# A change to a kernel

A Trainium2 kernel in raw Bass for eight cores. Each change is traced through the code before it is run; then its result is given, and at the end why.

## The inputs

From the reference program:

~~~python
kernel_name = 'mk_recurrent_d1_jaxref_1024_746985'
def setup_inputs(seed: int = 0):
    np.random.seed(seed)
    _w = jnp.asarray
    def _L0_attn_setup():
        import jax, jax.numpy as jnp
        import numpy as np
        N, B, C = (288, 64, 1024)
        H = 16
        P_PER_TASK = 4
        NUM_TASKS = 7
        def _prompt_mask(n, p, num_tasks, dtype):
            P = (num_tasks + 1) * p
            r = jnp.arange(n)[:, None]
            c = jnp.arange(n)[None, :]
            blocked = (c < P) & ~((r < P) & (r >= c // p * p))
            return jnp.where(blocked, -jnp.inf, 0.0).astype(dtype)
        key = jax.random.key(seed)
        k1, k2, k3 = jax.random.split(key, 3)
        x = jax.random.normal(k1, (N, B, C), dtype=jnp.float32)
        Wqkv = jax.random.normal(k2, (3 * C, C), dtype=jnp.float32) * 0.02
        bqkv = jnp.zeros((3 * C,), dtype=jnp.float32)
        Wproj = jax.random.normal(k3, (C, C), dtype=jnp.float32) * 0.02
        bproj = jnp.zeros((C,), dtype=jnp.float32)
        return {'x': x, 'Wqkv': Wqkv, 'bqkv': bqkv, 'Wproj': Wproj, 'bproj': bproj}
    _L0_attn_in = _L0_attn_setup()
    def _L0_ffn_setup():
        import jax, jax.numpy as jnp
        import numpy as np
        B, S, D_IN, D_OUT, N_COMP = (4, 2048, 1024, 1024, 8)
        key = jax.random.key(seed)
        kx, ksw, kcw = jax.random.split(key, 3)
        sel_lim = (6.0 / (D_IN + D_OUT * N_COMP)) ** 0.5
        comp_lim = (6.0 / (D_OUT + D_IN)) ** 0.5
        return {'x': jax.random.normal(kx, (B, S, D_IN), dtype=jnp.float32), 'sel_w': jax.random.uniform(ksw, (D_OUT * N_COMP, D_IN), minval=-sel_lim, maxval=sel_lim, dtype=jnp.float32), 'sel_b': jnp.zeros((D_OUT * N_COMP,), dtype=jnp.float32), 'comp_w': jax.random.uniform(kcw, (N_COMP, D_OUT, D_IN), minval=-comp_lim, maxval=comp_lim, dtype=jnp.float32), 'comp_b': jnp.zeros((N_COMP, D_OUT), dtype=jnp.float32)}
    _L0_ffn_in = _L0_ffn_setup()
    _d = {
        "L0_attn_x": _L0_attn_in["x"],
        "L0_attn_Wqkv": _L0_attn_in["Wqkv"],
        "L0_attn_bqkv": _L0_attn_in["bqkv"],
        "L0_attn_Wproj": _L0_attn_in["Wproj"],
        "L0_attn_bproj": _L0_attn_in["bproj"],
        "L0_ffn_sel_w": _L0_ffn_in["sel_w"],
        "L0_ffn_sel_b": _L0_ffn_in["sel_b"],
        "L0_ffn_comp_w": _L0_ffn_in["comp_w"],
        "L0_ffn_comp_b": _L0_ffn_in["comp_b"],
    }
    _x0 = _d["L0_attn_x"]
    _d["L0_attn_x"] = jax.random.normal(jax.random.fold_in(jax.random.key(seed), 1), (4, 4096, 1024), dtype=_x0.dtype)
    del _x0
    return _d
~~~

## The kernel

This version passes the check below.

~~~python
import numpy as np
from contextlib import ExitStack
import concourse.bass as bass
import concourse.mybir as mybir
from concourse.bass_utils import run_bass_kernel_spmd
F32 = mybir.dt.float32
BF16 = mybir.dt.bfloat16
U16 = mybir.dt.uint16
AF = mybir.ActivationFunctionType
ALU = mybir.AluOpType
AX = mybir.AxisListType
NCORES = 8
NSEQ = 4
IBC = 512
NT = 16
CM = 1024
KC = 8
NC = 8
HD = 64
SCALE = float(HD) ** -0.5
NCOMP = 8
NXT = 7
NRING = 8
NQKV = 96
NH = 128
NPIECE = 24 + 2 * 64 + 8
def half_of(h):
    return h // 16, (h // 2) % 8, h % 2
def cmp_steps(h):
    oc, w, half = half_of(h)
    return oc * 14 + (w - 1) * 2 + half + 1
def av_unit(h):
    j = (h - 6) // 3
    return j if h >= 6 and h % 3 == 0 and j < 32 else None
def proj_after(h):
    if h == NH - 1:
        return [5, 6, 7]
    return [(h - 107) // 4] if h >= 107 and (h - 107) % 4 == 0 else []
def group_order():
    groups = []
    for h in range(NH):
        groups += [("s", h), ("c", h)]
        for oc in proj_after(h):
            groups += [("p", 2 * oc), ("p", 2 * oc + 1)]
    return groups
def piece_order():
    pieces = [("q", i) for i in range(24)]
    for kind, at in group_order():
        if at % 2 == 0:
            pieces.append((kind, at // 2))
    return pieces
GROUPS = group_order()
PIECES = piece_order()
GROUP_AT = {g: i for i, g in enumerate(GROUPS)}
PIECE_AT = {g: i for i, g in enumerate(PIECES)}
def gate_at(h):
    g = h - 18
    if g < 0 or g % 16 > 1:
        return None
    return g // 16, g % 16
def qkv_unit(c, comp, tb):
    if c < 2:
        return tb * 6 + c * 3 + comp
    return 24 + (c - 2) * 12 + comp * 4 + tb
def build_program():
    nc = bass.Bass("TRN2", target_bir_lowering=False)
    x_h = nc.dram_tensor("x", [NSEQ, IBC, CM], F32, kind="ExternalInput").ap()
    w_h = nc.dram_tensor("w", [NPIECE, 128, 1024], F32, kind="ExternalInput").ap()
    xf_h = nc.dram_tensor("xf", [NC, 128, 2048], F32, kind="ExternalInput").ap()
    bt_h = nc.dram_tensor("btab", [128, 160], F32, kind="ExternalInput").ap()
    aw_h = nc.dram_tensor("awgt", [2, 2, 16, NSEQ, IBC], BF16, kind="Internal").ap()
    out_h = nc.dram_tensor("out", [NC, 128, 2048], F32, kind="ExternalOutput").ap()
    es0 = ExitStack()
    es_q = ExitStack()
    es_g = ExitStack()
    es_x = ExitStack()
    es_r = ExitStack()
    def sb(es, name, shape, dt):
        return es.enter_context(nc.sbuf_tensor(name, shape, dt))
    xnT = sb(es0, "xnT", [128, KC, 2048], BF16)
    ring = sb(es0, "ring", [128, NRING, KC, 128], BF16)
    Mx = sb(es0, "Mx", [128, 2, 1024], F32)
    Cb = sb(es0, "Cb", [128, 2, 1024], BF16)
    mask = sb(es0, "mask", [128, 2, 1024], U16)
    Aw = sb(es0, "Aw", [128, 1024], BF16)
    smd = sb(es0, "smd", [128, 1024], F32)
    smm = sb(es0, "smm", [128, 256], F32)
    smz = sb(es0, "smz", [128, 256], F32)
    smr = sb(es0, "smr", [128, 256], F32)
    abuf = sb(es0, "abuf", [128, 2, 2048], BF16)
    P2 = sb(es0, "P2", [128, 2048], BF16)
    T1 = sb(es0, "T1", [128, 1024], F32)
    ident = sb(es0, "ident", [128, 128], BF16)
    Zr = sb(es0, "Zr", [128, 62], BF16)
    bt = sb(es0, "bt", [128, 160], F32)
    eps_t = sb(es0, "eps_t", [128, 1], F32)
    bn6 = sb(es0, "bn6", [128, 2, 12], F32)
    mv = sb(es0, "mv", [128, NT, 2], F32)
    std = sb(es0, "std", [128, NT], F32)
    rstd = sb(es0, "rstd", [128, NT], F32)
    nmr = sb(es0, "nmr", [128, NT], F32)
    vA = sb(es0, "vA", [128, NC + 1, 2048], BF16)
    vT = vA[:, 1:NC + 1, :]
    attnT = vA[:, 0:NC, :]
    qk = sb(es_q, "qk", [128, 3, 2, 2048], BF16)
    prod = sb(es_q, "prod", [128, 2, 2048], BF16)
    es_q.close()
    Fg = sb(es_g, "Fg", [128, NC, 2, 1024], BF16)
    xt = sb(es_x, "xt", [128, NXT, CM], F32)
    xnb = sb(es_x, "xnb", [128, 2, CM], BF16)
    es_x.close()
    xre = sb(es_r, "xre", [128, 8, 1024], F32)
    es_r.close()
    es_g.close()
    outs = abuf[:].rearrange("p a f -> p (a f)").bitcast(F32).rearrange("p (a f) -> p a f", a=2)
    psum = [es0.enter_context(nc.psum_tensor(f"slot{i}", [128, 1024], F32)) for i in range(3)]
    aux = es0.enter_context(nc.psum_tensor("aux", [128, 1024], F32))
    def qkv_bank(u):
        return psum[(u % 6) // 2][:, (u % 2) * 512:(u % 2) * 512 + 512]
    def slot(kind, at):
        return psum[GROUP_AT[kind, at] % 3]
    def aux_bank(i):
        return aux[:, (i % 2) * 512:(i % 2) * 512 + 512]
    def sem(name):
        return es0.enter_context(nc.semaphore(name))
    const_ok = sem("const_ok")
    aw_out = sem("aw_out")
    ab_in = [sem("ab_in0"), sem("ab_in1")]
    bt_in = sem("bt_in")
    x_in = [sem(f"x_in{i}") for i in range(NXT)]
    stat_ok = sem("stat_ok")
    var_ok = sem("var_ok")
    std_ok = sem("std_ok")
    rsq_ok = sem("rsq_ok")
    rs_ok = sem("rs_ok")
    xn_ok = sem("xn_ok")
    tr_pe = sem("tr_pe")
    tr_out = sem("tr_out")
    w_in = [sem(f"w_in{i}") for i in range(NRING)]
    qkv_pe = sem("qkv_pe")
    qkv_out = sem("qkv_out")
    prod_ok = sem("prod_ok")
    sc_pe = sem("sc_pe")
    sm_step = sem("sm_step")
    dif_ok = sem("dif_ok")
    exp_ok = sem("exp_ok")
    a_ok = sem("a_ok")
    s_pe = sem("s_pe")
    c_pe = sem("c_pe")
    s0_out = sem("s0_out")
    c_out = sem("c_out")
    mask_ok = sem("mask_ok")
    max_ok = sem("max_ok")
    cp_ok = sem("cp_ok")
    p2_ok = sem("p2_ok")
    t1_ok = sem("t1_ok")
    av_ok = sem("av_ok")
    xr_in = [sem(f"xr_in{i}") for i in range(8)]
    fg_ok = sem("fg_ok")
    proj_pe = sem("proj_pe")
    gate_ok = sem("gate_ok")
    out_ok = sem("out_ok")
    o_done = [sem("o_done0"), sem("o_done1")]
    def rows_of(t):
        return t // 4, slice((t % 4) * 128, (t % 4) * 128 + 128)
    def sync_program(e):
        for t in range(NT):
            nn, rows = rows_of(t)
            if t >= NXT:
                e.wait_ge(xn_ok, t - NXT + 1)
            e.dma_start(out=xt[:, t % NXT, :], in_=x_h[nn, rows, :]).then_inc(x_in[t % NXT], 16)
            if t == 3:
                e.dma_start(out=bt[:], in_=bt_h).then_inc(bt_in, 16)
        e.wait_ge(tr_pe, NT)
        for p in range(8):
            load_rows(e, p)
        e.wait_ge(a_ok, 1)
        for bq in range(4):
            for n2 in range(2):
                e.dma_start(out=aw_h[n2, :, :, :, bq * 128:bq * 128 + 128].rearrange("a h m b -> (a h) m b"),
                            in_=Aw[bq * 32:bq * 32 + 32, n2 * 512:n2 * 512 + 512].rearrange("p (m b) -> p m b", m=NSEQ)
                            ).then_inc(aw_out, 16)
        e.wait_ge(aw_out, 128)
        for j in range(32):
            c, n = j // 4, j % 4
            if j >= 2:
                e.wait_ge(p2_ok, j - 1)
            for hh in range(2):
                e.dma_start(out=abuf[hh * 64:hh * 64 + 64, j % 2, :],
                            in_=aw_h[n // 2, n % 2, 2 * c + hh].rearrange("m b -> (m b)").unsqueeze(0).broadcast_to(
                                (64, 2048))).then_inc(ab_in[j % 2], 16)
        for p in range(14):
            store_rows(e, p)
            if p < 8:
                load_rows(e, p + 8)
        store_rows(e, 14)
        store_rows(e, 15)
        e.wait_ge(o_done[0], 16 * 8)
        e.wait_ge(o_done[1], 16 * 8)
    def load_rows(e, p):
        e.dma_start(out=xre[:, p % 8, :],
                    in_=xf_h[p // 2, :, (p % 2) * 1024:(p % 2) * 1024 + 1024]).then_inc(xr_in[p % 8], 16)
    def store_rows(e, p):
        e.wait_ge(out_ok, p + 1)
        e.dma_start(out=out_h[p // 2, :, (p % 2) * 1024:(p % 2) * 1024 + 1024],
                    in_=outs[:, p % 2, :]).then_inc(o_done[p % 2], 16)
    def tensor_program(e):
        def weight(i):
            return ring[:, i % NRING]
        def weight_wait(i):
            e.wait_ge(w_in[i % NRING], 16 * (i // NRING + 1))
        def tile_transposes(t):
            e.wait_ge(xn_ok, t + 1)
            if t >= 2:
                e.wait_ge(tr_out, t - 1)
            bank = aux_bank(t).bitcast(BF16)
            for k in range(KC):
                tr = e.transpose(bank[:, k * 128:(k + 1) * 128], xnb[:, t % 2, k * 128:(k + 1) * 128], ident[:])
            tr.then_inc(tr_pe, 1)
        def qkv_matmuls(c, comp, tb):
            u, i = qkv_unit(c, comp, tb), c * 3 + comp
            if u >= 6:
                e.wait_ge(qkv_out, u - 5)
            for k in range(KC):
                mm = e.matmul(qkv_bank(u), weight(i)[:, k, :], xnT[:, k, tb * 512:(tb + 1) * 512],
                              start=(k == 0), stop=(k == KC - 1))
            mm.then_inc(qkv_pe, 1)
        def score_matmuls(j):
            c, n = j // 4, j % 4
            e.wait_ge(prod_ok, j + 1)
            pj = prod[:, j % 2, :].rearrange("p (m b) -> p m b", m=NSEQ)
            row = (n % 2) * 16 + 2 * c
            for bq in range(4):
                mm = e.matmul(aux[bq * 32:bq * 32 + 32, (n // 2) * 512:(n // 2) * 512 + 512],
                              Zr[:, 30 - row:62 - row], pj[:, :, bq * 128:bq * 128 + 128],
                              start=(c == 0 and n % 2 == 0), stop=(c == NC - 1 and n % 2 == 1))
            mm.then_inc(sc_pe, 1)
        def slot_wait(kind, at):
            g = GROUP_AT[kind, at] - 3
            if g < 0:
                return
            kind, at = GROUPS[g]
            if kind == "c":
                e.wait_ge(c_out, at + 1)
            elif kind == "p":
                e.wait_ge(gate_ok, at + 1)
            elif half_of(at)[1] == 0:
                e.wait_ge(s0_out, half_of(at)[0] * 2 + at % 2 + 1)
            else:
                e.wait_ge(max_ok, cmp_steps(at))
        def half_matmuls(kind, at, rows):
            i = PIECE_AT[kind, at // 2]
            if at % 2 == 0:
                weight_wait(i)
            slot_wait(kind, at)
            ps = slot(kind, at)
            for q in range(2):
                tok = (at % 2) * 1024 + q * 512
                for k in range(KC):
                    mm = e.matmul(ps[:, q * 512:(q + 1) * 512], weight(i)[:, k, :], rows[:, k, tok:tok + 512],
                                  start=(k == 0), stop=(k == KC - 1))
            return mm
        e.wait_ge(const_ok, 6)
        for t in range(4):
            tile_transposes(t)
        for tb in range(4):
            e.wait_ge(tr_out, 4 * tb + 4)
            for i in range(6):
                if tb == 0:
                    weight_wait(i)
                qkv_matmuls(i // 3, i % 3, tb)
                if tb < 3 and i in (1, 2, 4, 5):
                    tile_transposes(4 * tb + 4 + (1, 2, 4, 5).index(i))
        for c in range(2, NC):
            for comp in range(3):
                weight_wait(c * 3 + comp)
                for tb in range(4):
                    qkv_matmuls(c, comp, tb)
                    at = comp * 4 + tb
                    if c == 2 and at % 3 == 2:
                        score_matmuls(2 * (at // 3))
                        score_matmuls(2 * (at // 3) + 1)
                    elif at % 3 == 2:
                        score_matmuls((c - 1) * 4 + at // 3)
        e.wait_ge(qkv_out, NQKV)
        for h in range(NH):
            half_matmuls("s", h, xnT).then_inc(s_pe, 1)
            if h == 0:
                score_matmuls(28)
                score_matmuls(29)
            half_matmuls("c", h, xnT).then_inc(c_pe, 1)
            if h == 0:
                score_matmuls(30)
                score_matmuls(31)
            for oc in proj_after(h):
                if oc == 0:
                    e.wait_ge(av_ok, 32)
                for half in range(2):
                    half_matmuls("p", 2 * oc + half, attnT).then_inc(proj_pe, 1)
    def scalar_program(e):
        def square_root(t):
            e.wait_ge(var_ok, t + 1)
            e.activation(std[:, t:t + 1], mv[:, t, 1:2], AF.Sqrt, bias=eps_t[:]).then_inc(std_ok, 1)
        def normalize(t):
            e.wait_ge(rs_ok, t + 1)
            if t >= 2:
                e.wait_ge(tr_pe, t - 1)
            e.activation(xnb[:, t % 2, :], xt[:, t % NXT, :], AF.Identity, scale=rstd[:, t:t + 1],
                         bias=nmr[:, t:t + 1]).then_inc(xn_ok, 1)
        def qkv_evict(c, comp, tb):
            u = qkv_unit(c, comp, tb)
            e.wait_ge(qkv_pe, u + 1)
            if comp < 2 and c >= 3:
                e.wait_ge(prod_ok, (c - 2) * 4)
            dst = vT[:, c, tb * 512:(tb + 1) * 512] if comp == 2 else qk[:, c % 3, comp, tb * 512:(tb + 1) * 512]
            e.activation(dst, qkv_bank(u), AF.Identity, bias=bt[:, c * 3 + comp:c * 3 + comp + 1]).then_inc(qkv_out, 1)
        def ffn_evict(h):
            oc, w, half = half_of(h)
            if w == 0:
                e.wait_ge(s_pe, h + 1)
                if oc:
                    e.wait_ge(max_ok, cmp_steps(h - 2))
                col = 24 + oc * 8
                e.activation(Mx[:, half, :], slot("s", h)[:], AF.Identity,
                             bias=bt[:, col:col + 1]).then_inc(s0_out, 1)
                dst = Fg[:, oc, half, :]
            else:
                if cmp_steps(h) > 2:
                    e.wait_ge(cp_ok, cmp_steps(h) - 2)
                dst = Cb[:, cmp_steps(h) % 2, :]
            e.wait_ge(c_pe, h + 1)
            col = 88 + oc * 8 + w
            e.activation(dst, slot("c", h)[:], AF.Identity, bias=bt[:, col:col + 1]).then_inc(c_out, 1)
        def gate(oc, half):
            e.wait_ge(cp_ok, oc * 14 + 12 + half + 1)
            e.activation(Fg[:, oc, half, :], Fg[:, oc, half, :], AF.Silu).then_inc(fg_ok, 1)
        e.wait_ge(const_ok, 6)
        square_root(0)
        for t in range(4):
            square_root(t + 1)
            normalize(t)
        e.wait_ge(bt_in, 16)
        for tb in range(4):
            for i in range(6):
                if tb < 3 and i in (0, 1, 3, 4):
                    t = 4 * tb + 4 + (0, 1, 3, 4).index(i)
                    if t + 1 < NT:
                        square_root(t + 1)
                    normalize(t)
                qkv_evict(i // 3, i % 3, tb)
        for c in range(2, NC):
            for comp in range(3):
                for tb in range(4):
                    qkv_evict(c, comp, tb)
        for h in range(NH):
            ffn_evict(h)
            if h == 1:
                e.wait_ge(dif_ok, 1)
                e.activation(smd[:], smd[:], AF.Exp, scale=SCALE).then_inc(exp_ok, 1)
            if gate_at(h):
                gate(*gate_at(h))
        gate(7, 0)
        gate(7, 1)
    def vector_program(e):
        def statistics(t):
            b = bn6[:, t % 2, :]
            e.wait_ge(x_in[t % NXT], 16 * (t // NXT + 1))
            if t >= 2:
                e.wait_ge(var_ok, t - 1)
            e.bn_stats(b[:, 0:6], xt[:, t % NXT, 0:512]).then_inc(stat_ok, 1)
            e.bn_stats(b[:, 6:12], xt[:, t % NXT, 512:1024]).then_inc(stat_ok, 1)
            e.wait_ge(stat_ok, 2 * t + 2)
            e.bn_aggr(mv[:, t, :], b).then_inc(var_ok, 1)
        def inverse_root(t):
            e.wait_ge(std_ok, t + 1)
            e.reciprocal(rstd[:, t:t + 1], std[:, t:t + 1]).then_inc(rsq_ok, 1)
            e.wait_ge(rsq_ok, t + 1)
            e.scalar_tensor_tensor(out=nmr[:, t:t + 1], in0=mv[:, t, 0:1], scalar=-1.0, in1=rstd[:, t:t + 1],
                                   op0=ALU.mult, op1=ALU.mult).then_inc(rs_ok, 1)
        def tile_evict(t):
            e.wait_ge(tr_pe, t + 1)
            e.tensor_copy(out=xnT[:, :, t * 128:(t + 1) * 128],
                          in_=aux_bank(t).bitcast(BF16).rearrange("p (k b) -> p k b", k=KC)).then_inc(tr_out, 1)
        def products(j):
            c, n = j // 4, j % 4
            e.wait_ge(qkv_out, qkv_unit(c, 1, 3) + 1)
            if j >= 2:
                e.wait_ge(sc_pe, j - 1)
            q_n = qk[:, c % 3, 0, n * 512:(n + 1) * 512].unsqueeze(1).broadcast_to((128, NSEQ, 512))
            e.tensor_tensor(out=prod[:, j % 2, :].rearrange("p (m b) -> p m b", m=NSEQ),
                            in0=qk[:, c % 3, 1, :].rearrange("p (m b) -> p m b", m=NSEQ),
                            in1=q_n, op=ALU.mult).then_inc(prod_ok, 1)
        def by_m(tile):
            return tile[:].rearrange("p (a m b) -> p a m b", a=2, m=NSEQ)
        def by_b(tile):
            return tile[:].rearrange("p (a m b) -> p a b m", a=2, m=NSEQ)
        def over_m(tile):
            return tile[:].rearrange("p (a b) -> p a b", a=2).unsqueeze(2).broadcast_to((128, 2, NSEQ, 128))
        def softmax_head():
            e.wait_ge(sc_pe, 32)
            e.tensor_reduce(out=smm[:], in_=by_b(aux), axis=AX.X, op=ALU.max).then_inc(sm_step, 1)
            e.wait_ge(sm_step, 1)
            e.tensor_tensor(out=by_m(smd), in0=by_m(aux), in1=over_m(smm), op=ALU.subtract).then_inc(dif_ok, 1)
        def softmax_tail():
            e.wait_ge(exp_ok, 1)
            e.tensor_reduce(out=smz[:], in_=by_b(smd), axis=AX.X, op=ALU.add).then_inc(sm_step, 1)
            e.wait_ge(sm_step, 2)
            e.reciprocal(smr[:], smz[:]).then_inc(sm_step, 1)
            e.wait_ge(sm_step, 3)
            e.tensor_tensor(out=by_m(Aw), in0=by_m(smd), in1=over_m(smr), op=ALU.mult).then_inc(a_ok, 1)
        def compare(h):
            oc, w, half = half_of(h)
            n = cmp_steps(h)
            ps = slot("s", h)
            col = 24 + oc * 8 + w
            e.wait_ge(s_pe, h + 1)
            if w == 1:
                e.wait_ge(s0_out, oc * 2 + half + 1)
            else:
                e.wait_ge(max_ok, n - 2)
            if n > 2:
                e.wait_ge(cp_ok, n - 2)
            e.scalar_tensor_tensor(out=mask[:, n % 2, :], in0=ps[:], scalar=bt[:, col:col + 1], in1=Mx[:, half, :],
                                   op0=ALU.add, op1=ALU.is_gt).then_inc(mask_ok, 1)
            e.wait_ge(mask_ok, n)
            e.scalar_tensor_tensor(out=Mx[:, half, :], in0=ps[:], scalar=bt[:, col:col + 1], in1=Mx[:, half, :],
                                   op0=ALU.add, op1=ALU.max).then_inc(max_ok, 1)
        def choose(h):
            oc, w, half = half_of(h)
            n = cmp_steps(h)
            e.wait_ge(c_out, h + 1)
            e.wait_ge(mask_ok, n)
            if n > 2:
                e.wait_ge(cp_ok, n - 2)
            e.copy_predicated(out=Fg[:, oc, half, :], mask=mask[:, n % 2, :],
                              data=Cb[:, n % 2, :]).then_inc(cp_ok, 1)
        def weigh_values(j):
            c, n = j // 4, j % 4
            e.wait_ge(ab_in[j % 2], 32 * (j // 2 + 1))
            if j:
                e.wait_ge(t1_ok, j)
            e.tensor_tensor(out=P2[:], in0=abuf[:, j % 2, :], in1=vT[:, c, :], op=ALU.mult).then_inc(p2_ok, 1)
            e.wait_ge(p2_ok, j + 1)
            if j:
                e.wait_ge(av_ok, j)
            e.tensor_tensor(out=T1[:], in0=P2[:, 0:1024], in1=P2[:, 1024:2048], op=ALU.add).then_inc(t1_ok, 1)
            e.wait_ge(t1_ok, j + 1)
            e.tensor_tensor(out=attnT[:, c, n * 512:(n + 1) * 512], in0=T1[:, 0:512], in1=T1[:, 512:1024],
                            op=ALU.add).then_inc(av_ok, 1)
        def epilogue(p):
            oc, half = p // 2, p % 2
            if p >= 2:
                e.wait_ge(o_done[p % 2], 16 * (p // 2))
            e.wait_ge(proj_pe, p + 1)
            e.wait_ge(fg_ok, p + 1)
            e.scalar_tensor_tensor(out=outs[:, p % 2, :], in0=slot("p", p)[:], scalar=bt[:, 152 + oc:153 + oc],
                                   in1=Fg[:, oc, half, :], op0=ALU.add, op1=ALU.mult).then_inc(gate_ok, 1)
            e.wait_ge(gate_ok, p + 1)
            e.wait_ge(xr_in[p % 8], 16 * (p // 8 + 1))
            e.tensor_tensor(out=outs[:, p % 2, :], in0=outs[:, p % 2, :], in1=xre[:, p % 8, :],
                            op=ALU.add).then_inc(out_ok, 1)
        for step in range(NT + 3):
            if step < NT:
                statistics(step)
            if 1 <= step <= NT:
                inverse_root(step - 1)
            if step >= 3:
                tile_evict(step - 3)
        e.wait_ge(bt_in, 16)
        for j in range(32):
            products(j)
        softmax_head()
        softmax_tail()
        for h in range(NH):
            oc, w, half = half_of(h)
            if w:
                compare(h)
            if av_unit(h) is not None:
                weigh_values(av_unit(h))
            if w:
                choose(h)
            for oc in proj_after(h):
                epilogue(2 * oc)
                epilogue(2 * oc + 1)
    def gpsimd_program(e):
        e.memset(eps_t[:], 1e-5).then_inc(const_ok, 1)
        e.memset(ident[:], 0.0).then_inc(const_ok, 1)
        e.memset(Zr[:], 0.0).then_inc(const_ok, 1)
        e.wait_ge(const_ok, 3)
        e.affine_select(out=ident[:], in_=ident[:], compare_op=ALU.not_equal, fill=1.0, base=0,
                        pattern=[[-1, 128]], channel_multiplier=1).then_inc(const_ok, 1)
        e.wait_ge(const_ok, 4)
        e.memset(Zr[0:64, 30:31], 1.0).then_inc(const_ok, 1)
        e.wait_ge(const_ok, 5)
        e.memset(Zr[64:128, 31:32], 1.0).then_inc(const_ok, 1)
        e.wait_ge(x_in[2], 16)
        for i in range(NPIECE):
            if i >= NRING:
                j = i - NRING
                if j < 24:
                    e.wait_ge(qkv_pe, qkv_unit(j // 3, j % 3, 3) + 1)
                else:
                    kind, at = PIECES[j]
                    e.wait_ge({"s": s_pe, "c": c_pe, "p": proj_pe}[kind], 2 * at + 2)
            e.dma_start(out=ring[:, i % NRING].rearrange("p k o -> p (k o)"),
                        in_=w_h[i]).then_inc(w_in[i % NRING], 16)
    with nc.Block() as block:
        block.sync(sync_program)
        block.tensor(tensor_program)
        block.scalar(scalar_program)
        block.vector(vector_program)
        block.gpsimd(gpsimd_program)
    es0.close()
    return nc
def _prep_inputs(L0_attn_x, L0_attn_Wqkv, L0_attn_bqkv, L0_attn_Wproj,
                 L0_attn_bproj, L0_ffn_sel_w, L0_ffn_sel_b, L0_ffn_comp_w,
                 L0_ffn_comp_b):
    f32 = np.float32
    def stationary(rows):
        return rows.T.reshape(KC, 128, 128).transpose(1, 0, 2).reshape(128, 1024)
    wqkv = np.asarray(L0_attn_Wqkv, dtype=f32).reshape(3, NC, 128, CM)
    sel = np.asarray(L0_ffn_sel_w, dtype=f32).reshape(NC, 128, NCOMP, CM)
    cmp_ = np.asarray(L0_ffn_comp_w, dtype=f32).reshape(NCOMP, NC, 128, CM)
    wproj = np.asarray(L0_attn_Wproj, dtype=f32).reshape(NC, 128, CM)
    w = []
    for kind, at in PIECES:
        if kind == "q":
            w.append(stationary(wqkv[at % 3, at // 3]))
        elif kind == "s":
            w.append(stationary(sel[at // 8, :, at % 8]))
        elif kind == "c":
            w.append(stationary(cmp_[at % 8, at // 8]))
        else:
            w.append(stationary(wproj[at]))
    w = np.ascontiguousarray(np.stack(w))
    bqkv = np.asarray(L0_attn_bqkv, dtype=f32).reshape(3, NC, 128).transpose(2, 1, 0).reshape(128, 24)
    bsel = np.asarray(L0_ffn_sel_b, dtype=f32).reshape(NC, 128, NCOMP).transpose(1, 0, 2).reshape(128, 64)
    bcmp = np.asarray(L0_ffn_comp_b, dtype=f32).reshape(NCOMP, NC, 128).transpose(2, 1, 0).reshape(128, 64)
    bproj = np.asarray(L0_attn_bproj, dtype=f32).reshape(NC, 128).T
    bt = np.ascontiguousarray(np.concatenate([bqkv, bsel, bcmp, bproj], axis=1))
    x = np.asarray(L0_attn_x, dtype=f32)
    in_maps = []
    for c in range(NCORES):
        xc = np.ascontiguousarray(x[:, c * IBC:(c + 1) * IBC, :])
        xf = np.ascontiguousarray(xc.reshape(NSEQ * IBC, CM).T.reshape(NC, 128, NSEQ * IBC))
        in_maps.append(dict(x=xc, xf=xf, w=w, btab=bt))
    return in_maps
def tokens_first(o):
    return np.ascontiguousarray(np.asarray(o).reshape(CM, NSEQ, IBC).transpose(1, 2, 0))
def kernel(**inputs):
    in_maps = _prep_inputs(**inputs)
    nc = build_program()
    res = run_bass_kernel_spmd(nc, in_maps, core_ids=list(range(NCORES)))
    return np.concatenate([tokens_first(r["out"]) for r in res.results], axis=1)
~~~

## The check

Each version is built for the chip and then run in the instruction-level simulator with its race detector on. The run must end, and the outputs must be finite and agree with the reference within bounds. A version can fail by a data race, a semaphore race, a deadlock, NaN or inf, wrong values, a read of memory that it has not written, or a refusal by the build. The simulator fills memory that was never written with NaN and refuses most reads of bytes that still belong to an earlier tile. The race detector takes semaphore waits and drains, with what follows from them, as order. Queue order serves between TensorE's matmuls and transposes, except in the row-tile case below; on another engine it does not order a compute instruction's write after an earlier compute instruction's read, whatever the distance. It also counts as data races, when nothing orders them, two engines on one PSUM bank and 32-partition quadrant, reads included; two matmuls from different row tiles of one tiling mode into one bank and quadrant; and two Pool instructions in which different Q7 cores both read or both write the same 16 partitions, the cores being counted from each operand's start partition. A wait on an engine's compute instruction covers its earlier compute instructions. Most reads of SBUF or PSUM bytes last written under another tensor's name are refused, padding included.

## Change 1, to the kernel above

~~~diff
--- before.py
+++ after.py
@@ -36,6 +36,7 @@
     if h == NH - 1:
         return [5, 6, 7]
     return [(h - 107) // 4] if h >= 107 and (h - 107) % 4 == 0 else []
+LAST_PARTS = [(0, 512), (512, 256), (768, 256)]
 def group_order():
     groups = []
     for h in range(NH):
@@ -194,9 +195,11 @@
             if p < 8:
                 load_rows(e, p + 8)
         store_rows(e, 14)
-        store_rows(e, 15)
+        for i, (at, n) in enumerate(LAST_PARTS):
+            e.wait_ge(out_ok, 16 + i)
+            e.dma_start(out=out_h[7, :, 1024 + at:1024 + at + n], in_=outs[:, 1, at:at + n]).then_inc(o_done[1], 16)
         e.wait_ge(o_done[0], 16 * 8)
-        e.wait_ge(o_done[1], 16 * 8)
+        e.wait_ge(o_done[1], 16 * (7 + len(LAST_PARTS)))
     def load_rows(e, p):
         e.dma_start(out=xre[:, p % 8, :],
                     in_=xf_h[p // 2, :, (p % 2) * 1024:(p % 2) * 1024 + 1024]).then_inc(xr_in[p % 8], 16)
@@ -260,6 +263,15 @@
                     mm = e.matmul(ps[:, q * 512:(q + 1) * 512], weight(i)[:, k, :], rows[:, k, tok:tok + 512],
                                   start=(k == 0), stop=(k == KC - 1))
             return mm
+        def last_matmuls():
+            i = PIECE_AT["p", NC - 1]
+            slot_wait("p", 15)
+            ps = slot("p", 15)
+            for at, n in LAST_PARTS:
+                for k in range(KC):
+                    mm = e.matmul(ps[:, at:at + n], weight(i)[:, k, :], attnT[:, k, 1024 + at:1024 + at + n],
+                                  start=(k == 0), stop=(k == KC - 1))
+                mm.then_inc(proj_pe, 1)
         e.wait_ge(const_ok, 6)
         for t in range(4):
             tile_transposes(t)
@@ -295,8 +307,10 @@
             for oc in proj_after(h):
                 if oc == 0:
                     e.wait_ge(av_ok, 32)
-                for half in range(2):
-                    half_matmuls("p", 2 * oc + half, attnT).then_inc(proj_pe, 1)
+                half_matmuls("p", 2 * oc, attnT).then_inc(proj_pe, 1)
+                if oc < NC - 1:
+                    half_matmuls("p", 2 * oc + 1, attnT).then_inc(proj_pe, 1)
+        last_matmuls()
     def scalar_program(e):
         def square_root(t):
             e.wait_ge(var_ok, t + 1)
@@ -459,6 +473,18 @@
             e.wait_ge(xr_in[p % 8], 16 * (p // 8 + 1))
             e.tensor_tensor(out=outs[:, p % 2, :], in0=outs[:, p % 2, :], in1=xre[:, p % 8, :],
                             op=ALU.add).then_inc(out_ok, 1)
+        def last_epilogue():
+            e.wait_ge(o_done[1], 16 * 7)
+            e.wait_ge(fg_ok, 16)
+            e.wait_ge(xr_in[7], 32)
+            for i, (at, n) in enumerate(LAST_PARTS):
+                e.wait_ge(proj_pe, 16 + i)
+                e.scalar_tensor_tensor(out=outs[:, 1, at:at + n], in0=slot("p", 15)[:, at:at + n],
+                                       scalar=bt[:, 159:160], in1=Fg[:, NC - 1, 1, at:at + n],
+                                       op0=ALU.add, op1=ALU.mult).then_inc(gate_ok, 1)
+                e.wait_ge(gate_ok, 16 + i)
+                e.tensor_tensor(out=outs[:, 1, at:at + n], in0=outs[:, 1, at:at + n], in1=xre[:, 7, at:at + n],
+                                op=ALU.add).then_inc(out_ok, 1)
         for step in range(NT + 3):
             if step < NT:
                 statistics(step)
@@ -481,7 +507,9 @@
                 choose(h)
             for oc in proj_after(h):
                 epilogue(2 * oc)
-                epilogue(2 * oc + 1)
+                if oc < NC - 1:
+                    epilogue(2 * oc + 1)
+        last_epilogue()
     def gpsimd_program(e):
         e.memset(eps_t[:], 1e-5).then_inc(const_ok, 1)
         e.memset(ident[:], 0.0).then_inc(const_ok, 1)
~~~

### Trace

**Step 1. The hunks.**
- `LAST_PARTS = [(0, 512), (512, 256), (768, 256)]` is a new constant. The widths sum to 1024.
- Sync: `store_rows(e, 15)` becomes three stores from `outs[:, 1, ...]`, waiting on `out_ok` 16, 17 and 18. The final wait on `o_done[1]` becomes 16 * 10.
- Tensor: new `last_matmuls` writes `slot("p", 15)` in three column parts, each incrementing `proj_pe`.
- Tensor loop: half 15 leaves the loop, and `last_matmuls()` runs after it.
- Vector: new `last_epilogue` reads that slot, `bt`, `Fg` and `xre`. It writes `outs[:, 1]` and increments `gate_ok` and `out_ok` three times.
- Vector loop: `epilogue(15)` is dropped, and `last_epilogue()` follows.

**Step 2. Do the stores and the final count on sync agree?**
Stores 0 to 14 use `out_ok` 1 to 15. The three new stores wait on 16, 17 and 18. `o_done[1]` receives 16 each from p = 1, 3, ..., 13, which is seven stores or 112, then three more for 160. `16 * (7 + len(LAST_PARTS))` is 160. `o_done[0]` gets eight stores, p = 0 to 14 even, so 128 as before. The DRAM columns 1024:1536, 1536:1792 and 1792:2048 of `out_h[7]` are disjoint and cover half 15.

The intermediate value of `o_done[1]` is another possible concern, since three stores may be in flight on one semaphore. The only waiter after 112 is the final one at 160, which is the full total, so no partial count can satisfy it. The wait for 112 sits in `last_epilogue`, and the first part store needs `out_ok` 16, which comes after it. No part store can therefore contribute to 112.

**Step 3. Are the weights and the slot ready for `last_matmuls`?**
`PIECE_AT["p", 7]` is 159, the last piece, in ring slot 159 % 8 = 7. No `weight_wait` appears in `last_matmuls`. `half_matmuls("p", 14, attnT)` has `at % 2 == 0` and performs `weight_wait(159)` earlier on the same engine. The piece is not overwritten, because `NPIECE` is 160.

GPSIMD waits on `proj_pe` only for j up to 151. The last pieces run p4 = 152, s62, c62, s63, c63, p5, p6, p7 = 159. The `p` pieces with j at most 151 are therefore p0 to p3, needing `proj_pe` up to 8, which the unchanged halves supply.

The slot: there are 256 + 16 = 272 groups, so ("p", 15) is group 271 and takes `psum[271 % 3]` = `psum[1]`. Three groups back is ("p", 12), and `slot_wait` waits for `gate_ok` 13. `epilogue(12)` makes that thirteenth increment, after its read of the slot. The neighbours are `psum[0]` for half 14 and `psum[2]` for half 13, so other groups do not touch `psum[1]` at this point.

**Step 4. Do the semaphore counts permit progress?**
`proj_pe` is 15 after half 14, then 16, 17 and 18 from the three parts. `epilogue(14)` waits for 15. `last_epilogue` waits for `16 + i`, giving 16, 17 and 18. `gate_ok` is 15 after `epilogue(14)`, and then each part's first instruction makes it 16, 17 and 18, matched by `e.wait_ge(gate_ok, 16 + i)`.

`fg_ok` reaches 16 with `gate(7, 1)`, whose own wait is `cp_ok` 7 * 14 + 12 + 1 + 1 = 112, the last `choose`. `xr_in[7]` receives 16 from p = 7 and 16 from p = 15; the latter load is issued when p = 7 in the sync loop, so 32 arrives. No cycle shows up.

**Step 5. Operands and indices.**
The moving operand `attnT[:, k, 1024 + at:...]` has 512, 256 and 256 columns, within the 512 limit. Part 0 fills columns 0:512 of the slot, one bank. Parts 1 and 2 fill 512:768 and 768:1024. A bank is 2 KiB, or 512 fp32 values, so both lie in the second bank. No matmul crosses a bank.

The start flag of part 2 clears the written bits of that whole bank. The PSUM page of the Trainium skill says such a first matmul clears bits and not data. Part 1's eight accumulations are already issued on the same engine by then, so part 1's sums survive.

In the epilogue, `bt[:, 159:160]` equals column 152 + 7, the `bproj` column for output chunk 7, and the `Fg` and `xre` slices match the columns. The scalar_tensor_tensor has a single PSUM tensor input.

**Step 6. Is the write of `outs[:, 1]` ordered against the earlier store?**
The buffer was last stored for p = 13, and `e.wait_ge(o_done[1], 16 * 7)` covers that. Parts write disjoint columns, so the DMA of part 0 may read columns 0:512 while the Vector engine writes 512:768. The in-place add follows its `gate_ok` wait.

**Step 7. Can Vector read part 0 while TensorE writes part 1?**
Vector waits for `proj_pe` 16 and reads columns 0:512, the first bank of `psum[1]`. TensorE proceeds to columns 512:768, the second bank. These are different banks, so there is no conflict.

**Step 8. Can Vector read part 1 while TensorE writes part 2?**
At i = 1, Vector runs `e.wait_ge(proj_pe, 17)` and then reads `slot("p", 15)[:, 512:768]`. The 17th increment belongs to the last matmul of part 1. TensorE then issues the eight matmuls of part 2 into `ps[:, 768:1024]`.

Nothing between those parts makes TensorE wait: the loop body in `last_matmuls` holds only matmuls and `mm.then_inc(proj_pe, 1)`, and `slot_wait` ran once, for `gate_ok` 13. Nothing makes Vector wait for 18 before its part 1 read; that wait appears at i = 2.

Both accesses cover all 128 partitions, hence every quadrant, of the same second bank. Column ranges are disjoint, but the PSUM page of the Trainium skill states that two engines on one bank and quadrant collide even at disjoint columns, and the check counts this as a data race.

**Step 9. Does any indirect order close it?**
An order would need part 2's matmuls to complete before the read, or to start after it. The 17th increment covers only part 1 and earlier. `gate_ok` 17 is incremented by the read itself, and no TensorE instruction waits on it. `fg_ok`, `xr_in[7]` and `o_done[1]` come from sources that do not follow part 2.

Timing makes a real overlap plausible as well: Vector spends two 512-column fp32 instructions on part 0 before part 1, while TensorE runs its 16 matmuls of 256 columns. The pair is unordered whatever the timing.

**Step 10. Weighing.**
The counts, the slot reuse, the weights, the stores and the operand shapes all agree. One fault remains: the Vector read of columns 512:768 and the TensorE writes of columns 768:1024 share a PSUM bank with no order between them. It is in the code on every schedule, and nothing found stops the run earlier. The forecast is a data race on the second bank of `psum[1]`, at the last projection half.

Verdict before the run: it fails with a data race (chance of passing: 4 in 100).

### Result

The version failed with a data race.

~~~text
PsumBankConflict: PSUM bank conflict (core 0): DVE READ(slot1) and the earlier PE WRITE(slot1) both use PSUM bank 3, partitions 0-31, and nothing orders them: the earlier instruction is PE instruction #5384 and engine DVE is only synchronized with PE instructions through #5376.
Prior Instruction I-6204 :  PE Matmult out=[dt.float32@slot1_set+768:[[1024, 128], [1, 256]]] in=[dt.bfloat16@vA_set+16128:[[18432, 128], [1, 256]], dt.bfloat16@ring_set+8064:[[8192, 128], [1, 128]]] start_tensor_calc=False stop_tensor_calc=True tile_size=(128, 128) tile_position=(0, 0)  update:S[proj_pe]++1
Current Instruction I-8743 : DVE TensorScalarPtr out=[dt.float32@abuf_set+1536:[[2048, 128], [1, 256]]] in=[dt.float32@slot1_set+512:[[1024, 128], [1, 256]], dt.float32@bt_set+159:[[160, 128], [1, 1]], dt.bfloat16@Fg_set+15872:[[16384, 128], [1, 256]]] op0=AluOpType.add reverse0=False op1=AluOpType.mult reverse1=False apply_transpose=False is_tensor_scalar_addr=False is_scalar_tensor_tensor=True is_tensor_tensor_scan=False negate_second_output=False  update:S[gate_ok]++1
~~~

## Trying a fix

Step 8 found this fault: DVE's read of slot1 columns 512:768 follows proj_pe 17 only, covering PE through #5376, while PE #5384, eighth matmul of part 2, writes columns 768:1024 of the same bank 3. Giving part 2 another bank keeps all three parts.

~~~diff
--- before.py
+++ after.py
@@ -123,4 +123,6 @@
     def aux_bank(i):
         return aux[:, (i % 2) * 512:(i % 2) * 512 + 512]
+    def last_slot(at):
+        return slot("p", 15) if at < 768 else aux
     def sem(name):
         return es0.enter_context(nc.semaphore(name))
@@ -267,6 +269,6 @@
             i = PIECE_AT["p", NC - 1]
             slot_wait("p", 15)
-            ps = slot("p", 15)
             for at, n in LAST_PARTS:
+                ps = last_slot(at)
                 for k in range(KC):
                     mm = e.matmul(ps[:, at:at + n], weight(i)[:, k, :], attnT[:, k, 1024 + at:1024 + at + n],
@@ -480,5 +482,5 @@
             for i, (at, n) in enumerate(LAST_PARTS):
                 e.wait_ge(proj_pe, 16 + i)
-                e.scalar_tensor_tensor(out=outs[:, 1, at:at + n], in0=slot("p", 15)[:, at:at + n],
+                e.scalar_tensor_tensor(out=outs[:, 1, at:at + n], in0=last_slot(at)[:, at:at + n],
                                        scalar=bt[:, 159:160], in1=Fg[:, NC - 1, 1, at:at + n],
                                        op0=ALU.add, op1=ALU.mult).then_inc(gate_ok, 1)
~~~

Each part now has a bank of its own: two in slot1, the last in the second bank of aux. The new risk is reuse of aux, last read by the subtraction in softmax_head. TensorE's waits for av_ok 32 and gate_ok 13 rest on later Vector instructions, so they cover that read. Counts, space and column indices stay as they were, and no second fault is visible, so a pass is very likely. Chance of passing: 95 in 100.

The patched version passed the check.

The run confirms that no unordered pair on one PSUM bank remains and that the outputs agree; the patched version was not run on a chip. The patch cures the fault: part 2 is written to and read from the second bank of `aux`, with no wait added. The three parts, their `proj_pe` counts and the three stores are kept, so no overlap that the change set out to gain is given up. The code shows no other place to mend.

## Why change 1 failed

The deciding rule is in the check and on the PSUM page of the Trainium skill: two engines on one bank and quadrant collide, disjoint columns included.

In the kernel before the change, `half_matmuls` led to one `proj_pe` increment after both banks were written, so `epilogue(15)` read nothing early.

A chip is exposed too: the page reports `PSUM_COLLISION`, with colliding reads mostly getting wrong data. Whether the two accesses coincide in time there was not run.

The trace in hindsight. The forecast of a data race was right. Step 8 decided it, and step 9 rightly ruled out an indirect order.

Recounted: 272 groups with ("p", 15) at 271 in `psum[1]`; piece p7 at 159; `o_done[1]` at 112 then 160; `cp_ok` 112. All agree with the code.

The failing version's own run stopped at the conflict. The patched version keeps the counts, the slot waits and the stores of steps 2 to 6, and it passed with them; it changes only where part 2 is written and read. No step rested on left-out lines.

To carry over. When a matmul output is split so that another engine starts reading earlier, map each part to its 2 KiB PSUM bank: where a part shares a bank and quadrant with a later part, its read and the later part's matmuls need a wait between them, in one direction or the other, or one of the parts must go to a free bank, or to another quadrant where its partitions allow it.
